# A change to a kernel

A Trainium2 kernel in raw Bass. Each change is traced through the code before it is run; then its result is given, and at the end why.

## The inputs

From the reference program:

~~~python
kernel_name = 'mk_gnn_ffn_d1_gnn_r8_116ae7'
~~~

The reference program's inputs, by name, type and shape:

~~~text
x: float32 [6250, 256]
src: int32 [100000]
dst: int32 [100000]
edge_attr_3: float32 [100000, 3]
L0_gnn_W: float32 [256, 256]
L0_gnn_a_src: float32 [8, 32]
L0_gnn_a_dst: float32 [8, 32]
L0_gnn_edge_W: float32 [256, 3]
L0_gnn_edge_b: float32 [256]
L0_gnn_bias: float32 [256]
L0_ffn_Wr: float32 [256, 8]
L0_ffn_br: float32 [8]
L0_ffn_ln_g: float32 [8, 256]
L0_ffn_ln_b: float32 [8, 256]
L0_ffn_W1: float32 [8, 256, 1024]
L0_ffn_b1: float32 [8, 1024]
L0_ffn_W2: float32 [8, 1024, 256]
L0_ffn_b2: float32 [8, 256]
~~~

## The kernel

This version passes the check below. Parts that the changes do not touch are left out, as marked.

~~~python
from contextlib import ExitStack
import concourse.bass as bass
# ... lines 3 to 13 stand in the diff
KH = IN // P
HW = H * (D + 1)
HS = HD + H
J = -(-N // P)
NP = J * P
GT = 7
GROUPS = J // GT
U = 2
UE = U * P
CS = 8
CT = CS * U
SLOTS = -(-(-(-E // UE) + J - 1) // CS) * CS
PAIRS = SLOTS - J + 1
T = PAIRS * U
# ... lines 28 to 33 stand in the diff
RING, RENC, HJ, OH, OT = 18, 5, 4, 4, 3
LAG = 2 * CS
GATS = 6
MOE_TILES = (TOPK * NP + X * (P - 1)) // P
assert MOE_TILES % 2
# ... lines 39 to 44 left out
H_AT = 0
# ... lines 46 to 49 left out
ACC_AT = W2_AT + W2_WORDS
# ... lines 51 to 53 left out
REST_AT = ACC_AT + ACC_WORDS
# ... lines 55 to 63 left out
def semaphores(nc, ctx, *names):
    return [ctx.enter_context(nc.semaphore(n)) for n in names]
def merge_stats(nc, dve, st, mv, turn, merged, var_made):
    nc.vector.tensor_tensor(mv[:, 0, :], st[:, :, 1], st[:, :, 4], ALU.add).then_inc(merged, 1)
    nc.vector.tensor_tensor(mv[:, 1, :], st[:, :, 1], st[:, :, 4], ALU.subtract).then_inc(merged, 1)
    nc.vector.tensor_tensor(mv[:, 2, :], st[:, :, 2], st[:, :, 5], ALU.add).then_inc(merged, 1)
    dve.wait_ge(merged, turn * 4 + 2)
    nc.vector.tensor_tensor(mv[:, 1, :], mv[:, 1, :], mv[:, 1, :], ALU.mult).then_inc(merged, 1)
    nc.vector.tensor_scalar(mv[:, 4, :], mv[:, 0, :], 0.5, None, ALU.mult)
    dve.wait_ge(merged, turn * 4 + 4)
    nc.vector.scalar_tensor_tensor(mv[:, 3, :], mv[:, 1, :], IN / 4.0, mv[:, 2, :], ALU.mult, ALU.add).then_inc(var_made, 1)
def prepare(nc, c, d):
    with ExitStack() as ctx:
# ... lines 77 to 87 stand in the diff
            def __init__(self, start, end):
                self.at, self.end = start, end
            def take(self, n, rows=slice(0, P)):
                self.at += n
                assert self.at <= self.end
                return c.arena[rows, self.at - n:self.at]
        work, lists = Region(H_AT + J * HS, ACC_AT), Region(ACC_AT, REST_AT)
        row = slice(0, 1)
        h_all = c.h_all
        x_all = work.take(J * IN)
# ... lines 98 to 104 left out
        mv = work.take(5 * GT).rearrange("p (s k) -> p s k", k=GT)
        sd, rs = work.take(GT), work.take(GT)
        xn = work.take(GT * IN).rearrange("p (k i) -> p k i", k=GT)
        xT = work.take(3 * IN).rearrange("p (b i) -> p b i", b=3)
        hi_row, hi_tile, iota_t, val_row = (work.take(PAIRS, row) for _ in range(4))
        p_int, p_by32, p_by8 = (work.take(1) for _ in range(3))
        p_by32_f, p_by8_f, p_low = (work.take(1) for _ in range(3))
        bo_row, low_row = work.take(2 * 32), work.take(P)
        dst_rows, src_rows, rel, src_f, ea_rows = (lists.take(SG * n).rearrange("p (g e) -> p g e", g=SG) for n in (UE, UE, UE, UE, (EF + 1) * UE))
# ... lines 114 to 119 stand in the diff
        dst_pairs, src_pairs, ea_pairs = (table.rearrange("(s k) e -> s (k e)", **pairs) for table in (d.dst_rows, d.src_rows, d.ea_rows))
        ps = c.psum
        XT, HB, VAL = 0, 3, 6
        WA = HB + 2
        REL_AT, SRC_AT = 3, 4
        cuts = [(i, 0, GT) for i in range(GROUPS - 1)] + [(GROUPS - 1, 0, 4), (GROUPS - 1, 4, GT)]
        bank = lambda k: 2 if k == GT - 1 else k % 2
        block = ctx.enter_context(nc.Block())
        @block.gpsimd
        def _(pool):
            ia = dict(allow_small_or_imprecise_dtypes=True)
            pool.iota(c.iota_row[:, :], [[1, P]], base=0, channel_multiplier=0, **ia).then_inc(consts_made, 1)
            pool.iota(c.iota_p[:, :], [[0, 1]], base=0, channel_multiplier=1, **ia).then_inc(consts_made, 1)
            pool.memset(eps[:, :], LN_EPS).then_inc(consts_made, 1)
            pool.memset(c.ones[:, :], 1.0).then_inc(consts_made, 1)
            pool.iota(iota_t, [[1, PAIRS]], base=0, channel_multiplier=0, **ia).then_inc(consts_made, 1)
            pool.iota(slot_id, [[P, SG]], base=0, channel_multiplier=1, **ia).then_inc(consts_made, 1)
            pool.iota(p_int.bitcast(I32), [[0, 1]], base=0, channel_multiplier=1).then_inc(consts_made, 1)
            pool.iota(bo_row.rearrange("p (x r h) -> p x r h", x=2, h=H), [[-4, 2], [0, 4], [1, H]], base=0, channel_multiplier=0, **ia).then_inc(consts_made, 1)
            pool.iota(low_row.rearrange("p (t h) -> p t h", h=H), [[0, CT], [1, H]], base=0, channel_multiplier=0, **ia).then_inc(consts_made, 1)
            pool.wait_ge(t_made, 2)
            for g in range(SG):
                for rows, table in ((dst_rows, dst_pairs), (src_rows, src_pairs), (ea_rows, ea_pairs)):
# ... lines 143 to 148 stand in the diff
                sp.dma_start(hi_row.bitcast(I32), dst_pairs.rearrange("s e -> e s")[UE - 1:UE, :]).then_inc(hi_loaded, 16)
            for i in range(GROUPS):
                sp.dma_start(x_all[:, i * GT * IN:(i + 1) * GT * IN].rearrange("p (k i) -> p k i", k=GT), d.x[i * GT * P:(i + 1) * GT * P, :].rearrange("(k p) i -> p k i", p=P)
                             ).then_inc(x_loaded[i], 16)
            sp.wait_ge(zeros_made, 1)
# ... lines 154 to 158 left out
            with nc.allow_non_contiguous_dma(reason="column to row"):
                sp.dma_start(d.slot_j.rearrange("(g p) -> p g", p=P), j_col_i.bitcast(I32)).then_inc(t_stored, 16)
            sp.wait_ge(t_stored, 16)
            sp.dma_start(c.slot_j[:, :], d.slot_j.rearrange("(a s) -> a s", a=1)).then_inc(t_loaded, 16)
            def tables(n):
                i, k0, k1 = cuts[n]
                sp.wait_ge(h_copied, i * GT + k1 + 2)
# ... lines 166 to 207 stand in the diff
            act.dma_start(c.ln_g[:, :, :], d.ln_gT.rearrange("(k p) e -> p k e", p=P)).then_inc(small_loaded, 16)
            act.dma_start(c.ln_b[:, :, :], d.ln_bT.rearrange("(k p) e -> p k e", p=P)).then_inc(small_loaded, 16)
            def deviation(i):
                act.wait_ge(var_made, i + 1)
                nc.scalar.activation(sd, mv[:, 3, :], ACT.Sqrt, bias=eps[:, :], scale=1.0 / IN).then_inc(sd_made, 1)
# ... lines 213 to 219 left out
            def turn_back(q):
                act.wait_ge(turned, q + 1)
                to = c.nrel[:, q * 4 * P:(q + 1) * 4 * P].rearrange("p (g s k) -> p g k s", s=P, k=U)
                of = ps[:, VAL + q, 0:4 * P].rearrange("p (g k s) -> p g k s", s=P, k=U)
                for g in range(2):
                    last = nc.scalar.activation(to[:, g], of[:, g], ACT.Copy, scale=-1.0)
                last.then_inc(turned_back, 1)
# ... lines 227 to 240 left out
        def _(pe):
# ... lines 242 to 267 left out
            def turn_list(n, rows, made):
                pe.wait_ge(made, 1)
                for q in range(2):
                    if n:
                        pe.wait_ge(turned_back, q + 1)
# ... lines 273 to 277 left out
            for i in range(GROUPS):
# ... lines 279 to 282 left out
                        turn(i + 1, 0)
                    project(i, k)
                if i == REL_AT:
                    turn_list(0, rel, rel_made)
                if i == SRC_AT:
# ... lines 288 to 295 stand in the diff
            nc.vector.tensor_scalar(p_by32.bitcast(I32), p_int.bitcast(I32), 5, None, ALU.logical_shift_right).then_inc(derived, 1)
            nc.vector.tensor_scalar(p_by8.bitcast(I32), p_int.bitcast(I32), 3, None, ALU.logical_shift_right).then_inc(derived, 1)
            nc.vector.tensor_scalar(c.low_t[:, :], low_row[0:H, :], c.iota_p[0:H, :], None, ALU.is_equal)
            dve.wait_ge(derived, 2)
            nc.vector.tensor_copy(p_by32_f, p_by32.bitcast(I32)).then_inc(derived, 1)
            nc.vector.tensor_copy(p_by8_f, p_by8.bitcast(I32)).then_inc(derived, 1)
            dve.wait_ge(derived, 4)
            nc.vector.scalar_tensor_tensor(p_low, p_by8_f, -float(H), c.iota_p[:, :], ALU.mult, ALU.add).then_inc(derived, 1)
            nc.vector.tensor_scalar(c.block_ones[:, :], bo_row, p_by32_f, None, ALU.is_equal)
# ... lines 305 to 310 stand in the diff
            nc.vector.tensor_tensor(val_row, hi_tile.bitcast(I32), iota_t, ALU.add).then_inc(hi_row_made, 1)
            def statistics(i, k):
                if k == 0:
                    dve.wait_ge(x_loaded[i], 16)
                nc.vector.bn_stats(st[:, k, :], x_all[:, (i * GT + k) * IN:(i * GT + k + 1) * IN]).then_inc(stats, 1)
# ... lines 316 to 322 left out
            def normalise(i, k):
                if i:
                    dve.wait_ge(xT_made, (i - 1) * GT + (k + 1))
                nc.vector.tensor_scalar(xn[:, k, :], x_all[:, (i * GT + k) * IN:(i * GT + k + 1) * IN], mv[:, 4, k:k + 1],
                                        rs[:, k:k + 1], ALU.subtract, ALU.mult).then_inc(xn_made, 1)
            tiles = rel.rearrange("p g (k e) -> p (g k) e", k=U)
            links = link.rearrange("p (t e) -> p t e", e=P)
            def targets_and_sources():
                dve.wait_ge(tiles_gathered, 16 * 3 * SG)
                dve.wait_ge(j_made, 2)
                nc.vector.tensor_tensor(rel, dst_rows.bitcast(I32), j_col.unsqueeze(2).to_broadcast([P, SG, UE]), ALU.subtract).then_inc(rel_made, 1)
                nc.vector.tensor_copy(src_f, src_rows.bitcast(I32)).then_inc(src_made, 1)
            def same_node():
                dve.wait_ge(rel_made, 1)
                nc.vector.tensor_tensor(links[:, :, 1:P], tiles[:, :, 1:P], tiles[:, :, 0:P - 1], ALU.is_equal).then_inc(links_made, 1)
                nc.vector.memset(links[:, :, 0:1], -BIG).then_inc(links_made, 1)
                for q in range(1, 4):
                    nc.vector.tensor_tensor(ends[:, :, q], rel[:, :, (0, 0, P - 1, P)[q]], rel[:, :, (0, P - 1, P, UE - 1)[q]], ALU.is_equal).then_inc(ends_same, 1)
                dve.wait_ge(links_made, 2)
                nc.vector.tensor_scalar(links[:, :, 1:P], links[:, :, 1:P], -0.5, 2 * BIG, ALU.add, ALU.mult).then_inc(links_made, 1)
            def turn_back(q):
                dve.wait_ge(turned, 2 + q + 1)
                to = c.src[:, q * 4 * P:(q + 1) * 4 * P].rearrange("p (g s k) -> p g k s", s=P, k=U)
                of = ps[:, VAL + q, 0:4 * P].rearrange("p (g k s) -> p g k s", s=P, k=U)
                for g in range(2):
                    last = nc.vector.tensor_copy(to[:, g], of[:, g])
                last.then_inc(turned_back, 1)
# ... lines 350 to 356 left out
            nc.vector.tensor_copy(rhs_h[:, :, HD:HS], ps[:, WA, 0:KH * H].rearrange("p (k h) -> p k h", k=KH)).then_inc(wa_copied, 1)
# ... lines 358 to 362 left out
            for g in range(SG):
# ... lines 364 to 368 left out
                nc.vector.tensor_reduce(t_col[:, g:g + 1], below, AX.X, ALU.add).then_inc(counted, 1)
            dve.wait_ge(counted, SG)
            nc.vector.tensor_scalar(t_col, t_col, float(PAIRS - 1), None, ALU.min).then_inc(t_capped, 1)
            dve.wait_ge(t_capped, 1)
            nc.vector.tensor_tensor(j_col, slot_id, t_col, ALU.subtract).then_inc(j_made, 1)
            nc.vector.tensor_copy(t_col_i.bitcast(I32), t_col).then_inc(t_made, 1)
            dve.wait_ge(j_made, 1)
            nc.vector.tensor_scalar(j_col_i.bitcast(I32), j_col, float(HS), None, ALU.mult).then_inc(t_made, 1)
            nc.vector.tensor_scalar(j_col, j_col, float(P), None, ALU.mult).then_inc(j_made, 1)
            for i in range(1, GROUPS):
# ... lines 379 to 384 left out
                    merge(i + 1)
                if i == REL_AT:
                    targets_and_sources()
                if i == REL_AT + 1:
# ... lines 389 to 394 stand in the diff
    _, values = nc.values_load_multi_w_load_instructions(
        row, engines=(engine,), min_val=0, max_val=(J - 1) * HS,
        skip_runtime_bounds_check_because="t(s) is capped at PAIRS - 1, and s - t(s) lies from 0 to J - 1 as targets lie below N")
    return values
def edges(nc, c, d):
    with ExitStack() as ctx:
        (hd_done, enc_done, red_done, agg_done, back_done, turned, chained, spread, factored, flipped) = semaphores(
            nc, ctx, "g_hd", "g_enc", "g_red", "g_agg", "g_back", "g_turned", "g_chained", "g_spread", "g_factored", "g_flipped")
        (hj_made, relu_done, square_made, oh_made, red_taken, leaky_made, factor_made, exp_made, ex_made, first_kept) = semaphores(
            nc, ctx, "g_hj", "g_relu", "g_square", "g_oh", "g_redtaken", "g_leaky", "g_factor", "g_exp", "g_ex", "g_first")
        (oht_made, prod_made, msg_made, acc_made, alpha_made, scanned, ends_made, chain_scanned, fall_made,
         joined, shifted, diag_made, scale_made, rescaled, cleared, ends_listed) = semaphores(
            nc, ctx, "g_oht", "g_prod", "g_msg", "g_acc", "g_alpha", "g_scanned", "g_ends", "g_cscanned", "g_fall",
            "g_joined", "g_shifted", "g_diag", "g_scale", "g_rescaled", "g_cleared", "g_endl")
        gathered = semaphores(nc, ctx, *[f"g_gat{k}" for k in range(GATS)])
        rel_loaded = semaphores(nc, ctx, *[f"g_rel{b}" for b in range(OT)])
        ea_loaded = semaphores(nc, ctx, "g_ea0", "g_ea1")
        link_loaded = semaphores(nc, ctx, "g_link0", "g_link1")
        h_all = c.h_all
        acc = c.acc
        at, end = H_AT + J * HS, ACC_AT
        def take(n, rows=slice(0, P)):
            nonlocal at
            at += n
            assert at <= end
# ... lines 420 to 426 stand in the diff
        at, end = REST_AT, ARENA
        oh = take(OH * UE).rearrange("p (b k n) -> p b k n", b=OH, k=U)
        red = take(512)
        alpha, leaky, fwd, top, ex = (take(P) for _ in range(5))
# ... lines 431 to 434 left out
        heads = slice(0, H)
# ... lines 436 to 444 left out
        block = ctx.enter_context(nc.Block())
        def parts(ch):
            cut = min(CS, RING - ch * CS % RING)
            return [(0, cut)] + ([(cut, CS)] if cut < CS else [])
        def ring(ch, u0, u1):
            r0 = (ch * CS + u0) % RING
            return rows[:, r0:r0 + u1 - u0, :, :].rearrange("p r k n -> p (r k) n")
        @block.gpsimd
        def _(pool):
            pool.wait_ge(c.rows_stored, 16 * (GROUPS + 1))
            for s in range(SLOTS):
                half = s // 4
                if s % 4 == 0 and half >= 2:
                    pool.wait_ge(gathered[(half - 2) % GATS], ((half - 2) // GATS + 1) * 4 * U * 16)
                if s >= RING:
                    pool.wait_ge(agg_done, s - RING + 1)
                for k in range(U):
                    pool.indirect_dma_start(rows[:, s % RING, k, :], None, d.h_tab[:, :],
                                            bass.IndirectOffsetOnAxis(ap=c.src[:, s * U + k:s * U + k + 1], axis=0)).then_inc(gathered[half % GATS], 16)
        @block.sync
        def _(sp):
            def targets(half):
                if half >= OT:
                    sp.wait_ge(hd_done, 4 * (half - OT + 1))
                    sp.wait_ge(first_kept, (half - OT) // 2 + 1)
                sp.dma_start(oht[:, half % OT, :].rearrange("p (s e) -> p s e", e=UE), d.rel[1 + half * 4:1 + half * 4 + 4, :].partition_broadcast(P)
                             ).then_inc(rel_loaded[half % OT], 16)
            def attributes(half):
                if half >= 2:
# ... lines 474 to 487 stand in the diff
            targets(1)
            targets(2)
            sp.wait_ge(ends_listed, 2)
            sp.dma_start(d.ends.rearrange("(g p q) -> p g q", p=P, q=4), c.ends).then_inc(c.links_stored, 16)
            sp.wait_ge(c.links_stored, 32)
            links(0)
            links(1)
            for half in range(2, HALVES):
                attributes(half)
# ... lines 497 to 508 left out
        def _(act):
            def node_rows(s, js):
                if s >= HJ:
                    act.wait_ge(hd_done, (s - HJ) // 2 * 2 + 2)
                nc.scalar.copy(hj[:, s % HJ, :], h_all[:, ds(js[s % CS], HD)]).then_inc(hj_made, 1)
            def relu(g):
                half, y = divmod(g, 2)
                act.wait_ge(enc_done, half + 1)
# ... lines 517 to 519 left out
            def one_hot(a):
                if a >= OH:
                    act.wait_ge(agg_done, a - OH + 1)
                for k in range(U):
                    nc.scalar.activation(oh[:, a % OH, k, :], c.iota_row[:, :], ACT.Square, bias=c.nrel[:, a * U + k:a * U + k + 1]).then_inc(square_made, 1)
                act.wait_ge(square_made, U * (a + 1))
# ... lines 526 to 549 left out
            for i in range(NCH + 2):
                for k in range(CS):
# ... lines 552 to 568 left out
                    if s + 2 < SLOTS:
                        if (s + 2) % CS == 0:
                            js = load_words(nc, c.slot_j[0:1, s + 2:s + 2 + CS], mybir.EngineType.Activation)
                        node_rows(s + 2, js)
                    if 0 <= a + 2 < SLOTS:
                        one_hot(a + 2)
        @block.tensor
        def _(pe):
            def encode(half):
# ... lines 578 to 584 stand in the diff
                half, u = divmod(s // 2 * 2, 4)
                x = s % 2
                if u == 0 and x == 0:
                    pe.wait_ge(oht_made, half + 1)
                if x == 0:
# ... lines 590 to 596 left out
            def reduce(ch):
                pe.wait_ge(prod_made, CS * (ch + 1))
# ... lines 599 to 665 left out
        def _(dve):
            def select(half):
                dve.wait_ge(rel_loaded[half % OT], (half // OT + 1) * 16)
# ... lines 669 to 672 left out
            def product(s):
# ... lines 674 to 677 left out
                nc.vector.scalar_tensor_tensor(part, part, c.a_dst[:, x:x + 1], ps[:, HDT + x, :], ALU.add, ALU.mult).then_inc(prod_made, 1)
            def message(a):
                if a % CS == 0:
                    dve.wait_ge(ex_made, a // CS + 1)
                part = rows[:, a % RING, :, :]
                for k in range(U):
                    by_head = part[:, k, 0:HD].rearrange("p (h f) -> p h f", h=H)
                    last = nc.vector.tensor_tensor(by_head, by_head, part[:, k, HD:HS].unsqueeze(2).to_broadcast([P, H, D]), ALU.mult)
# ... lines 686 to 692 stand in the diff
                n = ACC_WORDS // CS
# ... lines 694 to 700 stand in the diff
                if a % CS == 0 and a:
                    dve.wait_ge(rescaled, 2 * (a // CS))
                a_j = acc[:, ds(js[a % CS], HS)]
                nc.vector.tensor_tensor(a_j, a_j, ps[:, sums_bank(a), 0:HS], ALU.add).then_inc(acc_made, 1)
            def logits(ch):
                dve.wait_ge(back_done, ch + 1)
                for half in (2 * ch, 2 * ch + 1):
                    dve.wait_ge(gathered[half % GATS], (half // GATS + 1) * 4 * U * 16)
# ... lines 709 to 715 left out
                nc.vector.scalar_tensor_tensor(alpha, alpha, 0.2, alpha, ALU.mult, ALU.max).then_inc(alpha_made, 1)
            def running_max(values, ch, n):
                b = ch % 2
                nc.vector.tensor_tensor_scan(fwd, link[:, b, 0:P], values, -BIG, ALU.min, ALU.max).then_inc(scanned, 1)
# ... lines 720 to 722 left out
            def tile_ends(ch):
# ... lines 724 to 726 left out
                nc.vector.tensor_tensor(by_tile.rearrange("p (t q) -> p t q", q=2), c.tile_mask[:, :].unsqueeze(2).to_broadcast([P, CT, 2]),
                                        ends.unsqueeze(1).to_broadcast([P, CT, 2]), ALU.mult).then_inc(ends_made, 1)
            def chain_tiles(ch):
# ... lines 730 to 739 left out
                nc.vector.tensor_scalar(fall, before, c_top[:, 0:1], 0.0, ALU.subtract, ALU.min).then_inc(fall_made, 1)
            def shift(ch):
                dve.wait_ge(spread, ch + 1)
                nc.vector.tensor_tensor(picks.rearrange("p (q t) -> p q t", q=2), ps[:, SM, 0:2 * CT].rearrange("p (t q) -> p q t", q=2),
                                        c.tile_mask[:, :].unsqueeze(1).to_broadcast([P, 2, CT]), ALU.mult).then_inc(joined, 1)
                dve.wait_ge(joined, 2 * ch + 1)
                nc.vector.tensor_reduce(ends, picks.rearrange("p (q t) -> p q t", q=2), AX.X, ALU.add).then_inc(joined, 1)
                dve.wait_ge(joined, 2 * ch + 2)
                running_max(top, ch, 2)
                nc.vector.tensor_tensor(ex, leaky, top, ALU.subtract).then_inc(shifted, 1)
            def fall_factors(ch):
                dve.wait_ge(factor_made, ch + 1)
                eye = c.ident[0:H, 0:H]
                nc.vector.scalar_tensor_tensor(diag, eye, fall, eye, ALU.mult, ALU.subtract).then_inc(diag_made, 1)
            def node_scale(ch):
                dve.wait_ge(factored, ch + 1)
                dve.wait_ge(first_kept, ch + 1)
                nc.vector.tensor_scalar(scale, ps[:, SM, 0:H], first[:, ch % 2:ch % 2 + 1], 1.0, ALU.mult, ALU.add).then_inc(scale_made, 1)
            def rescale(ch, j):
                dve.wait_ge(scale_made, ch + 1)
                dve.wait_ge(acc_made, CS * ch)
                a_j = acc[:, ds(j, HD)].rearrange("p (h f) -> p h f", h=H)
# ... lines 762 to 767 stand in the diff
            select(0)
            select(1)
            dve.wait_ge(c.prev_loaded, 16)
# ... lines 771 to 777 stand in the diff
                    now = 0 <= ch < NCH
                    if 0 <= a - 1 < SLOTS:
                        if k == 1:
                            js = load_words(nc, c.slot_j[0:1, a - 1:a - 1 + CS], mybir.EngineType.DVE)
                        take_sums(a - 1, js)
# ... lines 783 to 808 left out
def attend(nc, c, d):
    with ExitStack() as ctx:
        (den_step, biased, mean_made, x2_made, stats, merged, var_made, sd_made, scale_made, xn_made, xT_made, xT_copied, logits_made, logits_copied) = semaphores(
            nc, ctx, "t_den", "t_biased", "t_mean", "t_x2", "t_stats", "t_merged", "t_var", "t_sd", "t_scale", "t_xn", "t_xT", "t_xTc", "t_lg", "t_lgc")
        x_loaded = c.x_loaded
        x2_stored, xn_stored = semaphores(nc, ctx, *[f"t_x2st{b}" for b in range(XB)]), semaphores(nc, ctx, "t_xnst0", "t_xnst1")
# ... lines 815 to 818 left out
        def take(n):
            nonlocal at
            at += n
            assert at <= end
            return c.arena[:, at - n:at]
# ... lines 824 to 841 left out
        def _(sp):
# ... lines 843 to 856 left out
        def _(act):
# ... lines 858 to 884 left out
        def _(pe):
# ... lines 886 to 906 left out
        def _(dve):
            sums = acc.rearrange("p (k n) -> p k n", n=HS)
            def shares(n, k0, k1):
                nc.vector.tensor_scalar(den[:, k0:k1, :], sums[:, k0:k1, HD:HS], 1e-10, None, ALU.max).then_inc(den_step, 1)
                dve.wait_ge(den_step, 2 * n + 1)
                nc.vector.reciprocal(den[:, k0:k1, :], den[:, k0:k1, :]).then_inc(den_step, 1)
            def add_bias(i):
                dve.wait_ge(x_loaded[i % XB], 16 * (i // XB + 1))
                nc.vector.tensor_tensor(x2[i % XB], x2[i % XB], c.gnn_bias[:, :].unsqueeze(1).to_broadcast([P, GT, IN]), ALU.add).then_inc(biased, 1)
            def mean_of_rows(i):
# ... lines 917 to 919 left out
                nc.vector.tensor_tensor(att.rearrange("p (k h f) -> p k h f", k=GT, h=H), sums[:, i * GT:(i + 1) * GT, 0:HD].rearrange("p k (h f) -> p k h f", h=H),
                                        den[:, i * GT:(i + 1) * GT, :].unsqueeze(3).to_broadcast([P, GT, H, D]), ALU.mult).then_inc(mean_made, 1)
            def add_rows(i):
                dve.wait_ge(mean_made, i + 1)
                dve.wait_ge(biased, i + 1)
                nc.vector.tensor_tensor(x2[i % XB], x2[i % XB], att.rearrange("p (k i) -> p k i", k=GT), ALU.add).then_inc(x2_made, 1)
# ... lines 926 to 932 left out
            def scales(i):
# ... lines 934 to 938 left out
                nc.vector.tensor_tensor(shift[:, 0, :], mv[:, 4, :], rs[:, 1, :], ALU.mult).then_inc(scale_made, 1)
                nc.vector.tensor_tensor(l_scale[:, i * GT:(i + 1) * GT], sd[:, 1, :], rs[:, 0, :], ALU.mult).then_inc(scale_made, 1)
                dve.wait_ge(scale_made, 4 * i + 2)
                nc.vector.tensor_scalar(shift[:, 0, :], shift[:, 0, :], -1.0, None, ALU.mult).then_inc(scale_made, 1)
# ... lines 943 to 957 left out
            nc.vector.tensor_tensor(jx(logits), jx(ps[:, LG, 0:J * X]), l_scale.unsqueeze(2).to_broadcast([P, J, X]), ALU.mult).then_inc(logits_copied, 1)
            dve.wait_ge(logits_copied, 1)
            nc.vector.tensor_tensor(jx(logits), jx(logits), c.br[:, :].unsqueeze(1).to_broadcast([P, J, X]), ALU.add).then_inc(logits_copied, 1)
            dve.wait_ge(logits_copied, 2)
def route(nc, c, d):
    with ExitStack() as ctx:
        (iotas, step, p_made, ranks, gates_stored, list_step, rows_made, tiles_made, picked, listed) = semaphores(
            nc, ctx, "r_iotas", "r_step", "r_p", "r_ranks", "r_gatesst", "r_lstep", "r_rows", "r_tiles", "r_picked", "r_listed")
        logits = c.arena[:, LOGITS_AT:LOGITS_AT + J * X]
        C = J * X
        at = EX_AT
        def take(n):
            nonlocal at
            at += n
            assert at <= LOGITS_AT
            return c.arena[:, at - n:at]
        same, score_, oh1, oh2, rest, total, before, tile_of = (take(C) for _ in range(8))
# ... lines 975 to 998 left out
        def _(pool):
# ... lines 1000 to 1006 left out
        def _(sp):
# ... lines 1008 to 1016 left out
        def _(act):
# ... lines 1018 to 1027 left out
        def _(pe):
# ... lines 1029 to 1039 left out
        def _(dve):
# ... lines 1041 to 1086 left out
            nc.vector.tensor_tensor(before, before, ps[:, 0, 0:C], ALU.add).then_inc(step, 1)
            dve.wait_ge(step, 34)
            nc.vector.tensor_scalar(c.tile_e[:, :], tile_id[0:1, :], float(X - 1), None, ALU.min).then_inc(step, 1)
            nc.vector.tensor_tensor(jx(before), jx(before), over_j(offset), ALU.add).then_inc(step, 1)
            dve.wait_ge(step, 36)
            nc.vector.tensor_tensor(oh1, oh1, before, ALU.mult).then_inc(step, 1)
            nc.vector.tensor_tensor(oh2, oh2, before, ALU.mult).then_inc(step, 1)
            dve.wait_ge(step, 38)
            nc.vector.tensor_reduce(place[:, 0:J], jx(oh1), AX.X, ALU.add).then_inc(step, 1)
            nc.vector.tensor_reduce(place[:, J:2 * J], jx(oh2), AX.X, ALU.add).then_inc(step, 1)
            dve.wait_ge(step, 40)
            nc.vector.tensor_copy(c.place_i[:, :], place).then_inc(list_step, 1)
            nc.vector.tensor_scalar(token_here, tile_start, c.iota_p[:, :], None, ALU.add).then_inc(list_step, 1)
            nc.vector.tensor_scalar(pad, c.iota_p[:, :], float(TOPK), float(TOPK * NP + 1), ALU.mult, ALU.add).then_inc(list_step, 1)
            dve.wait_ge(list_step, 3)
            nc.vector.tensor_scalar(tile_i.bitcast(I32), c.place_i[:, :], 7, None, ALU.logical_shift_right).then_inc(list_step, 1)
            for k in range(TOPK):
                nc.vector.tensor_scalar(value[:, k * J:(k + 1) * J], token_here, float(TOPK), float(k + 1), ALU.mult, ALU.add).then_inc(list_step, 1)
# ... lines 1105 to 1107 left out
            nc.vector.scalar_tensor_tensor(row_no, tile_no, -float(P), place, ALU.mult, ALU.add).then_inc(list_step, 1)
# ... lines 1109 to 1121 left out
            nc.vector.tensor_scalar(unused, ps[:, 2, 0:LIST_TILES], 0.0, pad, ALU.is_equal, ALU.mult).then_inc(list_step, 1)
            dve.wait_ge(list_step, 9)
            nc.vector.scalar_tensor_tensor(code.bitcast(I32), unused, -1.0, ps[:, 2, 0:LIST_TILES], ALU.add, ALU.add).then_inc(list_step, 1)
# ... lines 1125 to 1128 left out
            for n, (ap, on) in enumerate(((token, AHEAD), (token, 0), (code, 0))):
                nc.vector.tensor_copy(c.lists[:, :, n], ap[:, on:on + MOE_TILES].bitcast(I32)).then_inc(list_step, 1)
            dve.wait_ge(list_step, 15)
def experts_of(nc, row, engine):
    _, values = nc.values_load_multi_w_load_instructions(
        row, engines=(engine,), min_val=0, max_val=X - 1, skip_runtime_bounds_check_because="route caps the table at X - 1")
    return values
def experts(nc, c, d):
    with ExitStack() as ctx:
        (x_loaded0, x_loaded1, b2_loaded, xT_made, xT_copied, w_copied, b1_turned, b1_made, up_done, gelu_done, down_done, sum_made, y_made, gate_done, idx_copied, table_loaded) = semaphores(
            nc, ctx, "e_x0", "e_x1", "e_b2", "e_xT", "e_xTc", "e_w", "e_b1t", "e_b1", "e_up", "e_gelu", "e_down", "e_sum", "e_y", "e_gate", "e_idx", "e_table")
        gate_loaded, y_stored = semaphores(nc, ctx, "e_gat0", "e_gat1"), semaphores(nc, ctx, "e_yst0", "e_yst1")
# ... lines 1141 to 1145 left out
        def take(n, rows=slice(0, P)):
            nonlocal at
            at += n
            assert at <= LOGITS_AT
            return c.arena[rows, at - n:at]
# ... lines 1151 to 1162 left out
        lists = c.lists.rearrange("p u n -> p (u n)")
        block = ctx.enter_context(nc.Block())
        @block.sync
        def _(sp):
            sp.dma_start(b2, d.b2.rearrange("e n -> (e n)").partition_broadcast(P)).then_inc(b2_loaded, 16)
        @block.gpsimd
        def _(pool):
# ... lines 1170 to 1172 left out
            def pass_gate():
                nc.gpsimd.tensor_tensor(c.gate[:, :], c.ones[0:1, 0:1], c.ones[0:1, 0:1], ALU.add).then_inc(gate_done, 1)
            def turn(i, b, rows=True):
# ... lines 1176 to 1191 left out
                pool.indirect_dma_start(d.out[:, :], bass.IndirectOffsetOnAxis(ap=c.idx[:, b, 1:2], axis=0), y[:, b, :], None,
                                        compute_op=ALU.add).then_inc(y_stored[b], 16)
# ... lines 1194 to 1209 left out
        def _(pe):
# ... lines 1211 to 1260 left out
        def _(act):
# ... lines 1262 to 1282 left out
        def _(dve):
# ... lines 1284 to 1303 left out
            def tile(i, b, prepare_next=True):
# ... lines 1305 to 1307 left out
                nc.vector.tensor_copy(c.idx[:, b, 0:3], lists[:, ds((i * 2 + b) * 3, 3)]).then_inc(idx_copied, 1)
# ... lines 1309 to 1318 left out
                nc.vector.tensor_tensor(y[:, b, :], ps[:, DOWN + b, 0:IN], b2[:, ds(e_now * IN, IN)], ALU.add).then_inc(sum_made, 1)
                dve.wait_ge(sum_made, i * 2 + (b + 1))
                nc.vector.tensor_scalar(y[:, b, :], y[:, b, :], gate[:, b:b + 1], None, ALU.mult).then_inc(y_made, 1)
# ... lines 1322 to 1328 left out
def program(nc, d):
    c = Chip()
    with ExitStack() as ctx:
        def sb(name, shape, dt=F32):
            return ctx.enter_context(nc.sbuf_tensor(name, shape, dt))
        c.arena = sb("arena", [P, ARENA])
        c.psum = ctx.enter_context(nc.psum_tensor("psum", [P, 8, 512], F32))
        c.iota_row = sb("iota_row", [P, P])
        c.iota_p = sb("iota_p", [P, 1])
        c.ident = sb("ident", [P, P])
        c.tri = sb("tri", [P, P])
        c.ones = sb("ones", [P, P])
# ... lines 1341 to 1347 stand in the diff
        c.b1_rows = c.arena[0:X * HID // P, LOGITS_AT - P:LOGITS_AT]
        c.a_dst = sb("a_dst", [P, KH])
        c.block_ones = sb("block_ones", [P, KH * 32])
        c.low = sb("low", [P, H])
        c.low_t = sb("low_t", [H, P])
        c.tile_mask = sb("tile_mask", [P, CT])
        c.src = sb("src", [P, SG * UE], I32)
        c.nrel = sb("nrel", [P, SG * UE])
        c.slot_j = sb("slot_j", [1, SG * P], I32)
        c.gnn_bias = sb("gnn_bias", [P, HD])
        c.wr = sb("wr", [P, KH, X])
        c.br = sb("br", [P, X])
        c.ln_g = sb("ln_g", [P, KH, X])
        c.ln_b = sb("ln_b", [P, KH, X])
        c.idx = sb("idx", [P, 2, 4], I32)
        c.gate = sb("gate", [1, 1])
        c.place_i = sb("place_i", [P, TOPK * J], I32)
        c.lists = c.src[:, 0:3 * MOE_TILES].rearrange("p (u n) -> p u n", n=3)
# ... lines 1366 to 1379 stand in the diff
            stage(nc, c, d)
def kernel(**inputs):
    import numpy as np
    import concourse.bacc as bacc
# ... lines 1384 to 1388 left out
    ea = np.zeros((EF + 1, EP), f)
    ea[:EF, :E] = np.asarray(inputs["edge_attr_3"]).T
    ea[EF] = 1.0
# ... lines 1392 to 1396 left out
    ew = np.zeros((EF + 1, H, D + 1), f)
# ... lines 1398 to 1418 left out
~~~

## The check

Each version is built for the chip and then run in the instruction-level simulator with its race detector on. The run must end, and the outputs must be finite and agree with the reference within bounds. A version can fail by a data race, a semaphore race, a deadlock, NaN or inf, wrong values, a read of memory that it has not written, or a refusal by the build. The simulator fills memory that was never written with NaN and refuses most reads of bytes that still belong to an earlier tile.

## Change 1, to the kernel above

~~~diff
--- before.py
+++ after.py
@@ -3,11 +3,13 @@
 from concourse import mybir
 F32 = mybir.dt.float32
 I32 = mybir.dt.int32
+BF16 = mybir.dt.bfloat16
 ALU = mybir.AluOpType
 ACT = mybir.ActivationFunctionType
 AX = mybir.AxisListType
 ds = bass.ds
 P = 128
+PARTS = 3
 N, IN, H, D, EF, E = 6250, 256, 8, 32, 3, 100000
 X, HID, TOPK = 8, 1024, 2
 HD = H * D
@@ -28,6 +30,9 @@
 NCH = SLOTS // CS
 EP = T * P
 R = 8
+AF = PARTS * EF
+AK = PARTS * AF + PARTS
+assert AK <= 32
 SG = -(-SLOTS // P)
 TS = SLOTS * U
 HALVES = 2 * NCH
@@ -77,11 +82,11 @@
         (consts_made, zeros_made, w_loaded, small_loaded, hi_loaded, hi_tile_made, hi_row_made, val_in_psum, below_made, counted,
          t_capped, j_made, t_made, t_stored, t_loaded, wa_made, wa_copied, stats, merged, var_made, sd_made, rs_made, xn_made,
          xT_made, xT_copied, h_made, h_copied, zeros_stored, tiles_gathered, rel_made, src_made, turned,
-         turned_back, derived, links_made, ends_same) = semaphores(
+         turned_back, derived, links_made, ends_same, split) = semaphores(
             nc, ctx, "p_consts", "p_zeros", "p_w", "p_small", "p_hi", "p_hitile", "p_hirow", "p_val", "p_below", "p_counted",
             "p_tcap", "p_j", "p_tmade", "p_tstored", "p_tloaded", "p_wa", "p_wacopied", "p_stats", "p_merged", "p_var", "p_sd", "p_rs",
             "p_xn", "p_xT", "p_xTcopied", "p_h", "p_hcopied", "p_zerost", "p_tilegat", "p_rel", "p_srcf",
-            "p_turned", "p_back", "p_derived", "p_links", "p_endsame")
+            "p_turned", "p_back", "p_derived", "p_links", "p_endsame", "p_split")
         rows_stored, lists_stored, rel_stored, prev_loaded = c.rows_stored, c.lists_stored, c.rel_stored, c.prev_loaded
         x_loaded = semaphores(nc, ctx, *[f"p_x{i}" for i in range(GROUPS)])
         class Region:
@@ -114,6 +119,11 @@
         link = lists.take(SG * UE)
         ends = lists.take(SG * 4).rearrange("p (g q) -> p g q", q=4)
         prev = lists.take(SG)
+        pieces = lists.take(2 * AF * UE // 2).bitcast(BF16).rearrange("p (b j f k e) -> p b j f k e", b=2, j=PARTS, f=EF, k=U)
+        rest = lists.take(EF * UE).rearrange("p (f k e) -> p f k e", f=EF, k=U)
+        w_rows, w_rest, w_last = (work.take(P) for _ in range(3))
+        w_piece = work.take(P // 2).bitcast(BF16)
+        row32, past, part1, part2 = (work.take(1) for _ in range(4))
         c.rel, c.ends, c.prev = rel, ends, prev
         eps = c.eps
         pairs = dict(k=U)
@@ -143,6 +153,20 @@
                     rows = rows[:, g, :] if rows is ea_rows else rows[:, g, :].bitcast(I32)
                     pool.indirect_dma_start(rows, None, table, bass.IndirectOffsetOnAxis(ap=t_col_i[:, g:g + 1].bitcast(I32), axis=0)
                                             ).then_inc(tiles_gathered, 16)
+            pool.wait_ge(tiles_gathered, 16 * 3 * SG)
+            for g in range(SG):
+                b = g % 2
+                if g >= 2:
+                    pool.wait_ge(lists_stored[b], 16 * (g // 2))
+                values = ea_rows[:, g, :].rearrange("p (k f e) -> p f k e", k=U, f=EF + 1)[:, 0:EF]
+                nc.gpsimd.tensor_copy(pieces[:, b, 0], values).then_inc(split, 1)
+                pool.wait_ge(split, 4 * g + 1)
+                nc.gpsimd.tensor_tensor(rest, values, pieces[:, b, 0], ALU.subtract).then_inc(split, 1)
+                pool.wait_ge(split, 4 * g + 2)
+                nc.gpsimd.tensor_copy(pieces[:, b, 1], rest).then_inc(split, 1)
+                pool.wait_ge(split, 4 * g + 3)
+                nc.gpsimd.tensor_tensor(pieces[:, b, 2], rest, pieces[:, b, 1], ALU.subtract).then_inc(split, 1)
+                pool.wait_ge(split, 4 * g + 4)
         @block.sync
         def _(sp):
             with nc.allow_non_contiguous_dma(reason="last target of each edge pair"):
@@ -166,42 +190,44 @@
                 sp.dma_start(d.h_tab[(i * GT + k0) * P:(i * GT + k1) * P, :].rearrange("(k p) n -> p k n", p=P),
                              h_all[:, (i * GT + k0) * HS:(i * GT + k1) * HS].rearrange("p (k n) -> p k n", k=k1 - k0)).then_inc(rows_stored, 16)
             def attributes(g):
-                of = ea_rows[:, g, :].rearrange("p (k f e) -> p k f e", k=U, f=EF + 1)
-                to = d.ea_slots[:, g * P:(g + 1) * P, :].rearrange("f p (k e) -> p k f e", k=U)
-                for k in range(U):
-                    sp.dma_start(to[:, k], of[:, k]).then_inc(lists_stored, 16)
+                sp.wait_ge(split, 4 * (g + 1))
+                sp.dma_start(d.ea_slots[:, g * P:(g + 1) * P, :].rearrange("t p e -> p t e"),
+                             pieces[:, g % 2].rearrange("p j f k e -> p (j f) (k e)")).then_inc(lists_stored[g % 2], 16)
             tables(0)
-            sp.wait_ge(tiles_gathered, 16 * 3 * SG)
+            tables(1)
             attributes(0)
+            tables(2)
             attributes(1)
-            tables(1)
-            attributes(2)
-            attributes(3)
-            tables(2)
             sp.wait_ge(rel_made, 1)
             sp.dma_start(d.rel[1:1 + SG * P, :].rearrange("(g p) e -> p g e", p=P), rel).then_inc(rel_stored, 16)
             tables(3)
+            attributes(2)
             sp.wait_ge(rel_stored, 16)
             sp.wait_ge(zeros_stored, 64)
             with nc.allow_non_contiguous_dma(reason="last target of the slot before"):
                 sp.dma_start(prev, d.rel[0:SG * P, UE - 1:UE].rearrange("(g p) e -> p (g e)", p=P)).then_inc(prev_loaded, 16)
             tables(4)
+            attributes(3)
             sp.wait_ge(links_made, 3)
             sp.dma_start(d.link.rearrange("(g p k) e -> p g (k e)", p=P, k=U), link.rearrange("p (g e) -> p g e", g=SG)).then_inc(c.links_stored, 16)
             for n in range(5, len(cuts)):
                 tables(n)
             sp.wait_ge(t_loaded, 16)
-            sp.wait_ge(small_loaded, 16 * 9)
+            sp.wait_ge(small_loaded, 16 * 14)
         @block.scalar
         def _(act):
             act.sem_inc(h_copied, 2)
+            act.dma_start(d.ew_half.rearrange("f (h d) -> f h d", d=D), d.ew.rearrange("f (h d) -> f h d", d=D + 1)[:, :, 0:D]).then_inc(small_loaded, 16)
             act.dma_start(w_nat, d.W.rearrange("(k p) i -> p k i", p=P)).then_inc(w_loaded, 16)
             act.dma_start(a_bd, d.a_bd.rearrange("(k p) h -> p k h", p=P)).then_inc(w_loaded, 16)
             for k in range(KH):
                 act.dma_start(rhs_h[:, k, 0:HD], d.WT[k * P:(k + 1) * P, :]).then_inc(w_loaded, 16)
+            act.wait_ge(small_loaded, 16)
+            act.wait_ge(zeros_made, 2)
             for r in range(4):
-                heads = d.ew.rearrange("f (h d) -> f h d", d=D + 1)[:, r % 2 * 4:r % 2 * 4 + 4, 0:D]
-                act.dma_start(c.ew[32 * r:32 * r + EF + 1, :].rearrange("f (h d) -> f h d", d=D), heads).then_inc(small_loaded, 16)
+                half = d.ew_half[:, r % 2 * P:r % 2 * P + P]
+                act.dma_start(w_rows[32 * r:32 * r + PARTS * AF, :], half[0:EF, :].partition_broadcast(PARTS * PARTS)).then_inc(small_loaded, 16)
+                act.dma_start(w_rows[32 * r + PARTS * AF:32 * r + AK, :], half[EF, :].partition_broadcast(PARTS)).then_inc(small_loaded, 16)
             act.dma_start(c.gnn_bias[:, :], d.gnn_bias.partition_broadcast(P)).then_inc(small_loaded, 16)
             act.dma_start(c.wr[:, :, :], d.Wr.rearrange("(k p) e -> p k e", p=P)).then_inc(small_loaded, 16)
             act.dma_start(c.br[:, :], d.br.partition_broadcast(P)).then_inc(small_loaded, 16)
@@ -288,8 +314,31 @@
                     turn_list(1, src_f, src_made)
         @block.vector
         def _(dve):
+            def part_masks():
+                nc.vector.scalar_tensor_tensor(row32, p_by32_f, -32.0, c.iota_p[:, :], ALU.mult, ALU.add).then_inc(derived, 1)
+                dve.wait_ge(derived, 6)
+                nc.vector.tensor_scalar(past, row32, float(PARTS * AF), None, ALU.is_ge).then_inc(derived, 1)
+                dve.wait_ge(derived, 7)
+                for n, mask in ((1, part1), (2, part2)):
+                    nc.vector.scalar_tensor_tensor(mask, row32, float(n * AF), past, ALU.is_ge, ALU.subtract).then_inc(derived, 1)
+                dve.wait_ge(derived, 9)
+                for n, mask in ((1, part1), (2, part2)):
+                    nc.vector.scalar_tensor_tensor(mask, row32, float(PARTS * AF + n), mask, ALU.is_ge, ALU.add).then_inc(derived, 1)
+            def split_weights():
+                dve.wait_ge(small_loaded, 16 * 14)
+                dve.wait_ge(derived, 11)
+                nc.vector.tensor_copy(w_piece, w_rows).then_inc(derived, 1)
+                dve.wait_ge(derived, 12)
+                nc.vector.scalar_tensor_tensor(w_rest, w_piece, part1, w_rows, ALU.mult, ALU.subtract).then_inc(derived, 1)
+                dve.wait_ge(derived, 13)
+                nc.vector.tensor_copy(w_piece, w_rest).then_inc(derived, 1)
+                dve.wait_ge(derived, 14)
+                nc.vector.scalar_tensor_tensor(w_last, w_piece, part2, w_rest, ALU.mult, ALU.subtract).then_inc(derived, 1)
+                dve.wait_ge(derived, 15)
+                nc.vector.tensor_copy(c.ew[:, :], w_last).then_inc(derived, 1)
             dve.sem_inc(xT_copied, 2)
             nc.vector.memset(zeros, 0.0).then_inc(zeros_made, 1)
+            nc.vector.memset(w_rows, 0.0).then_inc(zeros_made, 1)
             dve.wait_ge(consts_made, 9)
             nc.vector.tensor_scalar(c.ident[:, :], c.iota_row[:, :], c.iota_p[:, :], None, ALU.is_equal).then_inc(c.consts_ready, 1)
             nc.vector.tensor_scalar(c.tri[:, :], c.iota_row[:, :], c.iota_p[:, :], None, ALU.is_gt).then_inc(c.consts_ready, 1)
@@ -305,6 +354,7 @@
             nc.vector.tensor_scalar(c.tile_mask[:, :], c.iota_row[:, 0:CT], p_by8_f, None, ALU.is_equal)
             dve.wait_ge(derived, 5)
             nc.vector.tensor_scalar(c.low[:, :], c.iota_row[:, 0:H], p_low, None, ALU.is_equal)
+            part_masks()
             dve.wait_ge(hi_loaded, 16)
             nc.vector.tensor_scalar(hi_tile.bitcast(I32), hi_row.bitcast(I32), 7, None, ALU.logical_shift_right).then_inc(hi_tile_made, 1)
             dve.wait_ge(hi_tile_made, 1)
@@ -389,6 +439,7 @@
                     same_node()
             for q in range(2):
                 turn_back(q)
+            split_weights()
             dve.wait_ge(ends_same, 3)
             dve.wait_ge(turned_back, 4)
 def load_words(nc, row, engine):
@@ -420,7 +471,7 @@
             return c.arena[rows, at - n:at]
         renc = take(RENC * 2 * 512).rearrange("p (b x e) -> p b x e", b=RENC, x=2)
         oht = take(OT * 4 * UE).rearrange("p (b e) -> p b e", b=OT)
-        ea = take(2 * 512).rearrange("p (b e) -> p b e", b=2)
+        ea = take(2 * 512 // 2).bitcast(BF16).rearrange("p (b e) -> p b e", b=2)
         hj = take(HJ * HD).rearrange("p (b n) -> p b n", b=HJ)
         assert at >= XB_AT + XB * GT * IN
         rows = take(RING * U * HS).rearrange("p (r k n) -> p r k n", r=RING, k=U)
@@ -474,14 +525,16 @@
                     sp.wait_ge(enc_done, half - 1)
                 for r in range(4):
                     y = half * 4 + r // 2 * 2
-                    sp.dma_start(ea[32 * r:32 * r + EF + 1, half % 2, :].rearrange("p (s e) -> p s e", e=UE), d.ea_slots[:, y:y + 2, :]
+                    sp.dma_start(ea[32 * r:32 * r + PARTS * AF, half % 2, :].rearrange("p (s e) -> p s e", e=UE), d.ea_slots[:, y:y + 2, :].partition_broadcast(PARTS)
                                  ).then_inc(ea_loaded[half % 2], 16)
             def links(ch):
                 if ch >= 2:
                     sp.wait_ge(shifted, ch - 1)
                 sp.dma_start(link[:, ch % 2, 0:P], d.link[ch * CT:(ch + 1) * CT, :].unsqueeze(1).to_broadcast([CT, H, P])).then_inc(link_loaded[ch % 2], 16)
                 sp.dma_start(chain_link[:, ch % 2, 0:2 * CT], d.ends[ch * 2 * CT:(ch + 1) * 2 * CT].partition_broadcast(H)).then_inc(link_loaded[ch % 2], 16)
-            sp.wait_ge(c.lists_stored, 16 * U * SG)
+            for b in range(2):
+                sp.wait_ge(c.lists_stored[b], 16 * SG // 2)
+            sp.wait_ge(cleared, 1)
             attributes(0)
             targets(0)
             attributes(1)
@@ -578,7 +631,7 @@
                 pe.wait_ge(ea_loaded[half % 2], (half // 2 + 1) * 4 * 16)
                 pe.wait_ge(relu_done, 2 * half) if half else None
                 for r in range(4):
-                    rows_r = slice(32 * r, 32 * r + EF + 1)
+                    rows_r = slice(32 * r, 32 * r + AK)
                     last = nc.tensor.matmul(ps[:, ENC + r, :], c.ew[rows_r, :], ea[rows_r, half % 2, :], start=True, stop=True)
                 last.then_inc(enc_done, 1)
             def expand(s):
@@ -686,7 +739,8 @@
                 last.then_inc(msg_made, 1)
             def clear_sums(k):
                 if k == 0:
-                    dve.wait_ge(c.lists_stored, 16 * U * SG)
+                    for b in range(2):
+                        dve.wait_ge(c.lists_stored[b], 16 * SG // 2)
                     dve.wait_ge(c.links_stored, 32)
                     dve.wait_ge(c.rel_stored, 16)
                     dve.wait_ge(ends_listed, 2)
@@ -694,7 +748,7 @@
                 nc.vector.memset(acc[:, k * n:(k + 1) * n], 0.0).then_inc(cleared, 1)
             def take_sums(a, js):
                 if a == 0:
-                    dve.wait_ge(cleared, 3 + CS)
+                    dve.wait_ge(cleared, 4 + CS)
                 dve.wait_ge(agg_done, a + 1)
                 if a:
                     dve.wait_ge(acc_made, a)
@@ -762,6 +816,7 @@
                 nc.vector.tensor_tensor(a_j, a_j, scale.unsqueeze(2).to_broadcast([P, H, D]), ALU.mult).then_inc(rescaled, 1)
                 d_j = acc[:, ds(j + HD, H)]
                 nc.vector.tensor_tensor(d_j, d_j, scale, ALU.mult).then_inc(rescaled, 1)
+            nc.vector.memset(ea, 1.0).then_inc(cleared, 1)
             nc.vector.memset(link[:, :, P:P + 1], -BIG).then_inc(cleared, 1)
             nc.vector.memset(chain_link[:, :, 2 * CT:2 * CT + 1], -BIG).then_inc(cleared, 1)
             nc.vector.memset(c_fwd, -BIG).then_inc(cleared, 1)
@@ -771,7 +826,7 @@
             nc.vector.tensor_tensor(c.ends[:, :, 0], c.prev, c.rel[:, :, 0], ALU.is_equal).then_inc(ends_listed, 1)
             dve.wait_ge(ends_listed, 1)
             nc.vector.tensor_scalar(c.ends, c.ends, -0.5, 2 * BIG, ALU.add, ALU.mult).then_inc(ends_listed, 1)
-            dve.wait_ge(cleared, 3)
+            dve.wait_ge(cleared, 4)
             for i in range(NCH + 2):
                 for k in range(CS):
                     s, a, ch = CS * i + k, CS * i + k - LAG, i - 1
@@ -1341,7 +1396,7 @@
         c.eps = sb("eps", [P, 1])
         c.h_all = c.arena[:, H_AT:H_AT + J * HS]
         c.acc = c.arena[:, ACC_AT:ACC_AT + ACC_WORDS]
-        c.ew = sb("ew", [P, P])
+        c.ew = sb("ew", [P, P], BF16)
         c.w2 = c.arena[:, W2_AT:W2_AT + W2_WORDS].rearrange("p (e h n) -> p e h n", e=X, n=IN)
         c.x2 = [c.arena[:, XB_AT + b * GT * IN:XB_AT + (b + 1) * GT * IN].rearrange("p (k i) -> p k i", k=GT) for b in range(XB)]
         c.x_loaded = semaphores(nc, ctx, *[f"x_loaded{b}" for b in range(XB)])
@@ -1366,14 +1421,16 @@
         c.first_rows = c.src[:, 3 * MOE_TILES:3 * MOE_TILES + AHEAD]
         c.tile_e = sb("tile_e", [1, XS_TILES], I32)
         (c.consts_ready, c.w1_loaded, c.w2_loaded, c.b1_loaded) = semaphores(nc, ctx, "consts_ready", "w1_loaded", "w2_loaded", "b1_loaded")
-        (c.rows_stored, c.lists_stored, c.links_stored, c.rel_stored, c.prev_loaded) = semaphores(
-            nc, ctx, "rows_stored", "lists_stored", "links_stored", "rel_stored", "prev_loaded")
+        (c.rows_stored, c.links_stored, c.rel_stored, c.prev_loaded) = semaphores(
+            nc, ctx, "rows_stored", "links_stored", "rel_stored", "prev_loaded")
+        c.lists_stored = semaphores(nc, ctx, "lists_stored0", "lists_stored1")
         d.h_tab = nc.dram_tensor("h_tab", [NP, HS], F32)
         d.slot_j = nc.dram_tensor("slot_j_list", [SG * P], I32)
         d.rel = nc.dram_tensor("rel_list", [1 + SG * P, UE], F32)
         d.link = nc.dram_tensor("link_list", [SG * P * U, P], F32).ap()
         d.ends = nc.dram_tensor("end_list", [SG * P * 4], F32).ap()
-        d.ea_slots = nc.dram_tensor("ea_slots", [EF + 1, SG * P, UE], F32)
+        d.ea_slots = nc.dram_tensor("ea_slots", [AF, SG * P, UE], BF16)
+        d.ew_half = nc.dram_tensor("ew_half", [EF + 1, HD], F32).ap()
         d.xn = nc.dram_tensor("xn", [NP + P, IN], F32)
         d.gates = nc.dram_tensor("gates", [TOPK * (NP + P), 1], F32)
         for stage in STAGES:
~~~

### Trace

1. Hunks in order.
- Constants: `BF16`, `PARTS = 3`, `AF = 9`, `AK = 30`.
- Prepare gains the semaphore `split`; `lists` gains `pieces` and `rest`; `work` gains `w_rows`, `w_rest`, `w_last`, `w_piece`, `row32`, `past`, `part1`, `part2`.
- Pool splits edge attributes into three bf16 parts per group.
- Sync: `attributes(g)` becomes one DMA on `lists_stored[g % 2]`, reordered among `tables`; the final `small_loaded` count is 14.
- Scalar: `ew_half` is written in DRAM, then eight broadcast loads fill `w_rows`.
- Vector: `part_masks`, `split_weights`, a second `zeros_made` increment.
- Edges: `ea` is bf16 and half as large, memset to 1.0; `cleared` counts rise by one; `rows_r` is 30 rows; `lists_stored` waits become pairs.
- Program: `c.ew` is bf16, two `lists_stored` semaphores, `ea_slots` is [9, 512, 256] bf16, `ew_half` is [4, 256].

2. Sizes. N = 6250 gives J = 49; E = 100000 gives 391 pairs, so SLOTS = ceil((391 + 48)/8)*8 = 440, PAIRS = 392, SG = 4, NCH = 55, HALVES = 110.

3. Does `lists` still fit? The visible takes are 4*1024 + 4096 + 1024 + 16 + 4 = 9236 words; `pieces` is 2*9*256/2 = 2304 and `rest` is 768, together 12308. The accumulator must hold J*HS = 49*264 = 12936 words, since `take_sums` indexes up to `(J - 1) * HS` plus HS. The visible sum lies 628 words below that. `work` grows by 3*128 + 64 + 4 = 452 words; its total includes left-out lines and cannot be formed, nor can the XB_AT assertion after `hj`, where `at` drops by 512 words.

4. Are the Pool counts right? Each g increments `split` four times, with waits 4g+1 to 4g+4. At g = 0 the copy makes 1; the subtract waits 1 and makes 2; the second copy waits 2 and makes 3; the last subtract waits 3 and makes 4. `rest` for g = 1 is written only after `pool.wait_ge(split, 4 * g + 4)`, so its last reader has finished. These explicit waits also meet the Trainium skill's GPSIMD page, which says consecutive Pool instructions are not a barrier. All operands are in SBUF, so its PSUM ban is not touched. `ea_rows` is read after `tiles_gathered` reaches 192, all twelve gathers.

5. Can the two `pieces` buffers be overwritten while stored? At g = 2, b = 0 and Pool waits `lists_stored[0]` at 16, the full increment of `attributes(0)`; at g = 3 it waits `lists_stored[1]` at 16. `attributes(2)` cannot be issued until `split` is 12, which follows that wait, so only one store per semaphore is in flight. Final values are 32 each, and both `16 * SG // 2` waits equal 32.

6. Does Sync's new order make a cycle? It runs tables 0, 1, attributes 0, tables 2, attributes 1, rel, tables 3, attributes 2, prev, tables 4, attributes 3, link, tables 5 to 7. `attributes(0)` needs Pool, which needs `t_made` 2, produced by DVE before its loop from i = 1. `attributes(2)` needs g = 2, which needs only the store already issued as `attributes(0)`. `attributes(3)` needs the store of `attributes(1)`, issued earlier. `h_copied` comes from compute engines, and none of the printed waits there looks at Sync's list stores. No cycle. All eight `tables` are still issued, matching `16 * (GROUPS + 1)`.

7. Small loads: `ew_half` 1, the `w_rows` loop 8, then gnn_bias, wr, br, ln_g, ln_b: 14. `act.wait_ge(small_loaded, 16)` is executed before any other increment on that semaphore is issued, so 16 means the DRAM rows have landed; the read of `half` follows a completion. `act.wait_ge(zeros_made, 2)` puts the memset of `w_rows` before the loads. Sync's wait for `zeros_made` 1 is met by the first of two in-order DVE memsets, which is `zeros`, as intended.

8. Shapes of broadcasts. `half[0:EF, :].partition_broadcast(9)` is (9, 3, 128) into (27, 128). Could the build object? The untouched `link` load sends (16, 8, 128) into (128, 128), so leading dims need not match one to one. For `ea`, the source (3, 9, 2, 256) has its last two dims contiguous and merges to (3, 9, 512). Destination names each element once; a source may repeat.

9. DVE counts on `derived`: the old code ends at 5. `row32` makes 6, `past` 7, masks 8 and 9, second pass 10 and 11. `split_weights` waits 11 and produces 12, 13, 14, 15, 16, with each reader waiting on its producer. The last copy into `c.ew` makes 16, which nobody waits on; PE reads it in the next block. `c.low`, `c.low_t` and `c.block_ones` likewise carry no increment and are crossed by the block's end, so the block boundary is what orders it.

10. Is the weight arithmetic right? For row32 in 0..26, `part1` is (row >= 9), `part2` is (row >= 18). For 27, 28, 29, `past` cancels the first comparison and the second pass adds row >= 28 and row >= 29, giving weight parts 0, 1, 2. Then w_rest = w1*part1 - w. Part 0: -w, rounded -w1, w_last = w, stored as w1. Part 1: -(w - w1), w_last = w - w1, stored as w2. Part 2: w_rest = -(w - w1), w_piece = -w2, w_last = -w2 + (w - w1) = w3. The signs come out positive.

11. Do rows pair up? `ea` row = b*9 + j*3 + f with b the broadcast copy. `w_rows` row i holds feature i % 3 and its weight part is i // 9 = b. All nine products appear. Rows 27..29 of `ea` are 1.0 against the three bias parts. Column order in `ea_slots` is (k e), as before; `values` takes f 0..2 from (k f e). Three bf16 pieces of each factor retain roughly fp32 accuracy.

12. Who writes `ea` rows 27..29? `nc.vector.memset(ea, 1.0)` writes all partitions, first on `cleared`; Sync waits `cleared` 1 before `attributes(0)`. PE waits four loads per half, each issued after that memset, so PE is ordered after it too. Later loads write only 27 rows, so the ones survive. Last half 109: y reaches 438, rows 438..439 of 512.

13. The other `cleared` counts: four memsets then CS clears, so 4 and `4 + CS` agree. A wait on it in a left-out line cannot be checked. `acc` clears wait both `lists_stored`, and the Pool writes of `rest` ended in the previous block.

14. PE operands: both bf16, 30 partitions from 0, 32, 64, 96, output 512 fp32 per bank, a separate bank for each row tile. That respects the PSUM page's rule on row tiles. Widening `bitcast` to bf16 doubles the last dim: 64 words give 128 elements for `w_piece`, 512 words give 2*512 for `ea`, all word aligned. Mixed fp32 and bf16 inputs are converted to fp32 on VectorE; for the Pool elementwise path the skill says it computes in fp32.

15. Weighing: no order, count or value fault is found. The riskiest new access is PE's read of `ea` rows 27..29, closed by `sp.wait_ge(cleared, 1)` ahead of the loads PE waits for. Remaining doubt lies in unseen space totals and the builder's treatment of the broadcast and bitcast views. The forecast is that the version passes.

Verdict before the run: it passes the check (chance of passing: 82 in 100).

### Result

The version passed the check. It also gave the right result on a Trainium2 chip.

## Why change 1 passed

A near version failed with a semaphore race:

~~~text
SemaphoreRace: Pool (I-117) waits for semaphore $108 lists_stored >= 16, which can be met by SP (I-158) (incremented it to 16) and also by SP (I-162) (incremented it to 32): on hardware the wait may pass after either.
~~~

From that version to this one (the hunks that bear on the fault; 9 others are left out):

~~~diff
--- before.py
+++ after.py
@@ -159,5 +158,5 @@
                 b = g % 2
                 if g >= 2:
-                    pool.wait_ge(lists_stored, 16 * (g - 1))
+                    pool.wait_ge(lists_stored[b], 16 * (g // 2))
                 values = ea_rows[:, g, :].rearrange("p (k f e) -> p f k e", k=U, f=EF + 1)[:, 0:EF]
                 nc.gpsimd.tensor_copy(pieces[:, b, 0], values).then_inc(split, 1)
@@ -193,8 +192,6 @@
             def attributes(g):
                 sp.wait_ge(split, 4 * (g + 1))
-                if g >= 2:
-                    sp.wait_ge(lists_stored, 16 * (g - 1))
                 sp.dma_start(d.ea_slots[:, g * P:(g + 1) * P, :].rearrange("t p e -> p t e"),
-                             pieces[:, g % 2].rearrange("p j f k e -> p (j f) (k e)")).then_inc(lists_stored, 16)
+                             pieces[:, g % 2].rearrange("p j f k e -> p (j f) (k e)")).then_inc(lists_stored[g % 2], 16)
             tables(0)
             tables(1)
@@ -537,6 +533,7 @@
                 sp.dma_start(link[:, ch % 2, 0:P], d.link[ch * CT:(ch + 1) * CT, :].unsqueeze(1).to_broadcast([CT, H, P])).then_inc(link_loaded[ch % 2], 16)
                 sp.dma_start(chain_link[:, ch % 2, 0:2 * CT], d.ends[ch * 2 * CT:(ch + 1) * 2 * CT].partition_broadcast(H)).then_inc(link_loaded[ch % 2], 16)
-            sp.wait_ge(c.lists_stored, 16 * SG)
-            sp.wait_ge(ea_set, 1)
+            for b in range(2):
+                sp.wait_ge(c.lists_stored[b], 16 * SG // 2)
+            sp.wait_ge(cleared, 1)
             attributes(0)
             targets(0)
@@ -743,5 +740,6 @@
             def clear_sums(k):
                 if k == 0:
-                    dve.wait_ge(c.lists_stored, 16 * SG)
+                    for b in range(2):
+                        dve.wait_ge(c.lists_stored[b], 16 * SG // 2)
                     dve.wait_ge(c.links_stored, 32)
                     dve.wait_ge(c.rel_stored, 16)
@@ -1423,6 +1422,7 @@
         c.tile_e = sb("tile_e", [1, XS_TILES], I32)
         (c.consts_ready, c.w1_loaded, c.w2_loaded, c.b1_loaded) = semaphores(nc, ctx, "consts_ready", "w1_loaded", "w2_loaded", "b1_loaded")
-        (c.rows_stored, c.lists_stored, c.links_stored, c.rel_stored, c.prev_loaded) = semaphores(
-            nc, ctx, "rows_stored", "lists_stored", "links_stored", "rel_stored", "prev_loaded")
+        (c.rows_stored, c.links_stored, c.rel_stored, c.prev_loaded) = semaphores(
+            nc, ctx, "rows_stored", "links_stored", "rel_stored", "prev_loaded")
+        c.lists_stored = semaphores(nc, ctx, "lists_stored0", "lists_stored1")
         d.h_tab = nc.dram_tensor("h_tab", [NP, HS], F32)
         d.slot_j = nc.dram_tensor("slot_j_list", [SG * P], I32)
~~~

The easiest place to break is the reuse of the two `pieces` buffers. Pool comes to refill `pieces[:, 0]` at g = 2 while Sync's stores of g = 0 and g = 1 may both be in flight.

In the near version both stores incremented one `lists_stored`, and Sync waited on it only `if g >= 2`. Pool's `pool.wait_ge(lists_stored, 16 * (g - 1))` at g = 2 asks for 16. The message names that wait and two SP increments, to 16 and to 32; these are likely the stores of g = 0 and g = 1. The DMA page says a DMA's engines each post +1 as they finish, so two DMAs in flight on one semaphore can fill a count before the first has landed. Pool could then overwrite pieces still being read; that damage was not run.

Here `.then_inc(lists_stored[g % 2], 16)` gives each buffer its own semaphore and Pool waits `lists_stored[b]` for `16 * (g // 2)`, 16 at g = 2 and g = 3. The next store on the same semaphore needs `split` at 12 or 16, which Pool reaches only after that wait. So one store per semaphore is in flight. The final waits ask each for `16 * SG // 2` = 32, its whole total. The rule is in the message and the DMA page.

The trace in hindsight. The forecast was right, and step 5 decided it: "only one store per semaphore is in flight". Step 15 ranked the `ea` rows as the riskiest access, while the near version broke at the store semaphores that step 5 had closed. Steps 3 and 13 left the `work` total, the XB_AT assertion and unseen `cleared` waits to left-out lines; step 8 leaned on an analogy with the `link` load for the broadcast views. The passing build and check settle those doubts, and the chip run separately gave the right result.

To carry over. When a double-buffered store signals its buffer's reuse, check whether two stores can be in flight on one semaphore when a wait asks for less than their joint total; one semaphore per buffer, re-armed only after that wait, closes it.
